# Trip at which the scalar engine copies the transposed expert parameters out of the gate bank in the software-pipelined attention and MoE kernel

A Trainium2 kernel in raw Bass, reviewed for correctness before it was run.

## The reference

~~~python
import numpy as np
import jax
import jax.numpy as jnp
def _softmax(x, axis=-1):
    return jax.nn.softmax(x, axis=axis)
def _gelu(x):
    return jax.nn.gelu(x, approximate=True)
def _silu(x):
    return jax.nn.silu(x)
def _sigmoid(x):
    return jax.nn.sigmoid(x)
def _layernorm(x, axis=-1, eps=1e-05):
    m = jnp.mean(x, axis=axis, keepdims=True)
    v = jnp.var(x, axis=axis, keepdims=True)
    return (x - m) / jnp.sqrt(v + eps)
def _scatter_add(tgt, idx, src, axis=0):
    return tgt.at[idx].add(src)
def _segment_sum(src, seg, n):
    return jax.ops.segment_sum(src, seg, n)
kernel_name = 'mk_adaln_d1_jaxref_r8_6d5e88'
def setup_inputs(seed: int=0):
    np.random.seed(seed)
    _w = jnp.asarray
    def _L0_attn_setup():
        import math
        import jax, jax.numpy as jnp
        import numpy as np
        D = 128
        B, L = (4, 512)
        def _linear(x, W, b):
            return jnp.einsum('bld,ed->ble', x, W) + b
        def _ma_k_activation(x, k=0.02):
            x = x / math.sqrt(x.shape[-1])
            return jax.nn.sigmoid(x * k)
        def _ma_q_activation(x):
            x = -x / math.sqrt(x.shape[-1])
            return -jnp.where(x >= 0, x, 0.02 * x)
        key = jax.random.key(seed)
        ks = jax.random.split(key, 9)
        s = 1.0 / math.sqrt(D)
        return {'x': jax.random.normal(ks[0], (B, L, D), dtype=jnp.float32), 'Wq1': jax.random.uniform(ks[1], (D, D), jnp.float32, -s, s), 'bq1': jax.random.uniform(ks[2], (D,), jnp.float32, -s, s), 'Wk1': jax.random.uniform(ks[3], (D, D), jnp.float32, -s, s), 'bk1': jax.random.uniform(ks[4], (D,), jnp.float32, -s, s), 'Wk2': jax.random.uniform(ks[5], (D, D), jnp.float32, -s, s), 'bk2': jax.random.uniform(ks[6], (D,), jnp.float32, -s, s), 'Wproj': jax.random.uniform(ks[7], (D, D), jnp.float32, -s, s), 'bproj': jax.random.uniform(ks[8], (D,), jnp.float32, -s, s)}
    _L0_attn_in = _L0_attn_setup()
    def _L0_ffn_setup():
        import jax, jax.numpy as jnp
        import numpy as np
        E = 8
        D = 128
        F = 512
        S, B = (256, 2)
        LN_EPS = 1e-05
        def _moe_forward(input_features, centroids, ln_g, ln_b, W1, b1, W2, b2):
            s, b, d = input_features.shape
            x = jnp.swapaxes(input_features, 0, 1).reshape(-1, d)
            logits = x.astype(jnp.float32) @ centroids.astype(jnp.float32).T
            assign = jnp.argmax(logits, axis=-1)
            onehot = jax.nn.one_hot(assign, E, dtype=x.dtype)
            disp = jnp.einsum('te,td->etd', onehot, x)
            mu = disp.mean(-1, keepdims=True)
            var = disp.var(-1, keepdims=True)
            xn = (disp - mu) * jax.lax.rsqrt(var + LN_EPS)
            xn = xn * ln_g[:, None, :] + ln_b[:, None, :]
            h = jax.nn.relu(jnp.einsum('etd,edf->etf', xn, W1) + b1[:, None, :])
            y = jnp.einsum('etf,efd->etd', h, W2) + b2[:, None, :]
            y = disp + y
            out = jnp.einsum('te,etd->td', onehot, y)
            return jnp.swapaxes(out.reshape(b, s, d), 0, 1)
        key = jax.random.key(seed)
        ks = jax.random.split(key, 8)
        scale_in = 1.0 / np.sqrt(D)
        scale_ff = 1.0 / np.sqrt(F)
        return {'input_features': jax.random.normal(ks[0], (S, B, D), dtype=jnp.float32), 'centroids': jax.random.normal(ks[1], (E, D), dtype=jnp.float32) * scale_in, 'ln_g': jnp.ones((E, D), dtype=jnp.float32), 'ln_b': jnp.zeros((E, D), dtype=jnp.float32), 'W1': jax.random.normal(ks[2], (E, D, F), dtype=jnp.float32) * scale_in, 'b1': jax.random.normal(ks[3], (E, F), dtype=jnp.float32) * 0.01, 'W2': jax.random.normal(ks[4], (E, F, D), dtype=jnp.float32) * scale_ff, 'b2': jax.random.normal(ks[5], (E, D), dtype=jnp.float32) * 0.01}
    _L0_ffn_in = _L0_ffn_setup()
    _L0_c = _w((lambda *s: np.random.randn(*s).astype(np.float32) * 0.05)(32, 128))
    _L0_wmod = _w((lambda *s: np.random.randn(*s).astype(np.float32) * 0.05)(128, 6 * 128) * 128 ** (-0.5))
    _d = {'L0_attn_x': _L0_attn_in['x'], 'L0_attn_Wq1': _L0_attn_in['Wq1'], 'L0_attn_bq1': _L0_attn_in['bq1'], 'L0_attn_Wk1': _L0_attn_in['Wk1'], 'L0_attn_bk1': _L0_attn_in['bk1'], 'L0_attn_Wk2': _L0_attn_in['Wk2'], 'L0_attn_bk2': _L0_attn_in['bk2'], 'L0_attn_Wproj': _L0_attn_in['Wproj'], 'L0_attn_bproj': _L0_attn_in['bproj'], 'L0_ffn_centroids': _L0_ffn_in['centroids'], 'L0_ffn_ln_g': _L0_ffn_in['ln_g'], 'L0_ffn_ln_b': _L0_ffn_in['ln_b'], 'L0_ffn_W1': _L0_ffn_in['W1'], 'L0_ffn_b1': _L0_ffn_in['b1'], 'L0_ffn_W2': _L0_ffn_in['W2'], 'L0_ffn_b2': _L0_ffn_in['b2'], 'L0_c': _L0_c, 'L0_wmod': _L0_wmod}
    _x0 = _d['L0_attn_x']
    _d['L0_attn_x'] = jax.random.normal(jax.random.fold_in(jax.random.key(seed), 1), (32, 256, 128), dtype=_x0.dtype)
    del _x0
    return _d
def reference(L0_attn_x, L0_attn_Wq1, L0_attn_bq1, L0_attn_Wk1, L0_attn_bk1, L0_attn_Wk2, L0_attn_bk2, L0_attn_Wproj, L0_attn_bproj, L0_ffn_centroids, L0_ffn_ln_g, L0_ffn_ln_b, L0_ffn_W1, L0_ffn_b1, L0_ffn_W2, L0_ffn_b2, L0_c, L0_wmod):
    def _L0_attn_ref(x, Wq1, bq1, Wk1, bk1, Wk2, bk2, Wproj, bproj):
        import math
        import jax, jax.numpy as jnp
        import numpy as np
        D = 128
        B, L = (4, 512)
        def _linear(x, W, b):
            return jnp.einsum('bld,ed->ble', x, W) + b
        def _ma_k_activation(x, k=0.02):
            x = x / math.sqrt(x.shape[-1])
            return jax.nn.sigmoid(x * k)
        def _ma_q_activation(x):
            x = -x / math.sqrt(x.shape[-1])
            return -jnp.where(x >= 0, x, 0.02 * x)
        V = x
        K = jnp.exp(_linear(x, Wk1, bk1))
        K_cum = jnp.cumsum(K, axis=1) + 1e-06
        S = jnp.cumsum(K * V, axis=1) / K_cum
        Q = jax.nn.sigmoid(_linear(x, Wq1, bq1))
        O_ar = S * Q
        zero = jnp.zeros_like(x[:, :1, :])
        E = jnp.concatenate([zero, V[:, 1:, :] - O_ar[:, :-1, :]], axis=1)
        qk2_in = jnp.concatenate([zero, x[:, :-1, :]], axis=1)
        K2 = _ma_k_activation(_linear(qk2_in, Wk2, bk2))
        S2 = jnp.cumsum(K2 * E, axis=1)
        Q2 = _ma_q_activation(Q)
        Q2 = jnp.concatenate([zero, Q2[:, :-1, :]], axis=1)
        O_ma = S2 * Q2
        return _linear(O_ar + O_ma, Wproj, bproj)
    def _L0_ffn_ref(input_features, centroids, ln_g, ln_b, W1, b1, W2, b2):
        import jax, jax.numpy as jnp
        import numpy as np
        E = 8
        D = 128
        F = 512
        S, B = (256, 2)
        LN_EPS = 1e-05
        def _moe_forward(input_features, centroids, ln_g, ln_b, W1, b1, W2, b2):
            s, b, d = input_features.shape
            x = jnp.swapaxes(input_features, 0, 1).reshape(-1, d)
            logits = x.astype(jnp.float32) @ centroids.astype(jnp.float32).T
            assign = jnp.argmax(logits, axis=-1)
            onehot = jax.nn.one_hot(assign, E, dtype=x.dtype)
            disp = jnp.einsum('te,td->etd', onehot, x)
            mu = disp.mean(-1, keepdims=True)
            var = disp.var(-1, keepdims=True)
            xn = (disp - mu) * jax.lax.rsqrt(var + LN_EPS)
            xn = xn * ln_g[:, None, :] + ln_b[:, None, :]
            h = jax.nn.relu(jnp.einsum('etd,edf->etf', xn, W1) + b1[:, None, :])
            y = jnp.einsum('etf,efd->etd', h, W2) + b2[:, None, :]
            y = disp + y
            out = jnp.einsum('te,etd->td', onehot, y)
            return jnp.swapaxes(out.reshape(b, s, d), 0, 1)
        return _moe_forward(input_features, centroids, ln_g, ln_b, W1, b1, W2, b2)
    x = L0_attn_x
    mod = (_silu(L0_c) @ L0_wmod).reshape(L0_c.shape[0], 6, 1, -1)
    sa, ca, ga, sb, cb, gb = (mod[:, 0], mod[:, 1], mod[:, 2], mod[:, 3], mod[:, 4], mod[:, 5])
    ga = (2 * (ga >= 0) - 1) * jnp.maximum(jnp.abs(ga), 0.25)
    gb = (2 * (gb >= 0) - 1) * jnp.maximum(jnp.abs(gb), 0.25)
    h = _layernorm(x, axis=-1) * (1 + ca) + sa
    x = x + ga * _L0_attn_ref(h, L0_attn_Wq1, L0_attn_bq1, L0_attn_Wk1, L0_attn_bk1, L0_attn_Wk2, L0_attn_bk2, L0_attn_Wproj, L0_attn_bproj)
    h = _layernorm(x, axis=-1) * (1 + cb) + sb
    x = x + gb * _L0_ffn_ref(h, L0_ffn_centroids, L0_ffn_ln_g, L0_ffn_ln_b, L0_ffn_W1, L0_ffn_b1, L0_ffn_W2, L0_ffn_b2)
    return x
_drawn_inputs = setup_inputs
def setup_inputs(seed=0):
    import zlib
    import numpy as np
    out = dict(_drawn_inputs(seed))
    spreads = {'L0_ffn_ln_g': (1.0, 0.2), 'L0_ffn_ln_b': (0.0, 0.475)}
    factors = {'L0_attn_Wq1': 5.511,
     'L0_attn_bq1': 31.653,
     'L0_attn_Wk1': 3.595,
     'L0_attn_bk1': 64.0,
     'L0_attn_Wk2': 64.0,
     'L0_attn_bk2': 64.0,
     'L0_ffn_b1': 33.708,
     'L0_ffn_b2': 22.857}
    for name, (base, spread) in spreads.items():
        noise = np.random.default_rng([zlib.crc32(name.encode()), seed]).standard_normal(out[name].shape)
        drawn = base * np.exp(spread * noise) if base else spread * noise
        out[name] = jnp.asarray(drawn.astype(out[name].dtype))
    for name, factor in factors.items():
        out[name] = (out[name] * factor).astype(out[name].dtype)
    return out
~~~

## The kernel before

This version deadlocked:

~~~text
DeadlockException: Deadlock detected!
simulate(): machine quiescent with 34 timeline(s) still parked — deadlock:
  core 0 I-158: parked on SemWait { wait: SyncWait { sync_type: semaphore, id: 196, ant_name: Some("rows_scattered6"), wait_mode: sem_ge_imm, wait_value: Some(64), wait_reg: None }, receive_overhead_ns: 0 }
  core 0 I-1738: parked on SemWait { wait: SyncWait { sync_type: semaphore, id: 180, ant_name: Some("slots_ready"), wait_mode: sem_ge_imm, wait_value: Some(4), wait_reg: None }, receive_overhead_ns: 8 }
  core 0 I-2878: parked on DeviceAcquire { device: Engine { engine: PE, component: WAIT_STAGE }, role: OTHER, parts: DeviceParts { mask: 65535, mode: 0 } }
  core 0 I-2878: parked on SemWait { wait: SyncWait { sync_type: semaphore, id: 204, ant_name: Some("params_ready"), wait_mode: sem_ge_imm, wait_value: Some(1), wait_reg: None }, receive_overhead_ns: 29 }
  core 0 I-2879: parked on DeviceAcquire { device: Engine { engine: PE, component: WAIT_STAGE }, role: OTHER, parts: DeviceParts { mask: 65535, mode: 0 } }
  core 0 I-2880: parked on DeviceAcquire { device: Engine { engine: PE, component: WAIT_STAGE }, role: OTHER, parts: DeviceParts { mask: 65535, mode: 0 } }
  core 0 I-2881: parked on DeviceAcquire { device: Engine { engine: PE, component: WAIT_STAGE }, role: OTHER, parts: DeviceParts { mask: 65535, mode: 0 } }
  core 0 I-2883: parked on DeviceAcquire { device: Engine { engine: PE, component: WAIT_STAGE }, role: OTHER, parts: DeviceParts { mask: 65535, mode: 0 } }
[cut]
~~~

Parts that the change does not touch are left out, as marked.

~~~python
import math
from contextlib import ExitStack
import numpy as np
import concourse.bass as bass
from concourse import mybir
P = 128
F32 = mybir.dt.float32
BF16 = mybir.dt.bfloat16
I32 = mybir.dt.int32
ALU = mybir.AluOpType
ACT = mybir.ActivationFunctionType
AX = mybir.AxisListType
LN_EPS = 1e-5
CUM_EPS = 1e-6
MA_SLOPE = 0.02
MA_K = 0.02
LN_SCALE = 2.0 ** -44
LN_SHIFT = -44 * 0.6931471805599453
def build_block(nc, x, Wq1, bq1, Wk1, bk1, Wk2, bk2, Wproj, bproj, centroids, ln_g, ln_b,
                W1, b1, W2, b2, cond, wmod, out):
    B, L, D = x.shape
    E, _, F = W1.shape
    T = B * L
    NT = T // P
    CS = 2
    CT = CS * L
    CN = CT // P
    NC = T // CT
    GT = 2 * CN
    NG = NT // GT
    FT = 2 * P
    FS = FT // P
    NJ = T // FT + E - 1
    FC = F // P
    RS = T + FT
    W = D + 1
    RW = W + 2 * D
    NV = 2 + FC
    XR = 8
    RR = 8
    UR = 12
    FR = 9
    IR = 16
    WR = 3
# ... lines 45 to 47 left out
    ISQ = float(D) ** -0.5
    KAPPA = MA_SLOPE * ISQ
    STEPS = NC + 6
# ... lines 51 to 53 left out
    rows_dram = nc.dram_tensor("expert_rows", (E * RS + FT, RW), F32, kind="Internal").ap()
    gates_dram = nc.dram_tensor("gates_rows", (2, B, D), F32, kind="Internal").ap()
    shift_dram = nc.dram_tensor("shift_rows", (3, B, D), BF16, kind="Internal").ap()
    with ExitStack() as ctx:
        def sb(name, shape, dt=F32):
            return ctx.enter_context(nc.sbuf_tensor(name, shape, dt))
        def sem(name):
            return ctx.enter_context(nc.semaphore(name))
# ... lines 62 to 64 left out
        bank = [ctx.enter_context(nc.psum_tensor(f"bank{i}", [P, 512], F32)) for i in range(8)]
# ... lines 66 to 129 left out
        SR = carve([CS, L])
# ... lines 131 to 180 left out
        IN_X = XR * CN * D // (FS * RW)
# ... lines 182 to 526 left out
                    mm = pe.matmul(ps_gate[:, at:at + E], h2T[:, z % 2, t * P:(t + 1) * P], centT[:, :],
                                   start=True, stop=True)
                mm.then_inc(s_lg, 1)
                if z == 6:
                    pe.wait_ge(s_params, 48)
                    for n in range(NV):
                        mm = pe.transpose(ps_gate[:, GT * E + n * E:GT * E + (n + 1) * E],
                                          params[:, n * D:(n + 1) * D], ident[0:E, 0:E])
                    mm.then_inc(s_parp, 1)
            def turn_back(z):
                wait(pe, s_row, z)
                transposed(ps_h, lambda t: h2T[:, z % 2, t * P:(t + 1) * P]).then_inc(s_h2, 1)
            for c in range(-3, NC):
                a, n, q, z = c + 3, c + 2, c + 1, c - 3
                if in_a(z):
                    turn_z(z)
                if in_a(c):
                    wait(pe, s_x1, c)
                    if c == 0:
                        pe.wait_ge(s_mod, 4)
                        pe.wait_ge(s_shift, 16)
                    pe.matmul(ps_proj[:, :], ident[:, :], x_in[:, c % XR, :, :].rearrange("p t d -> p (t d)"),
                              start=True, stop=False)
                    pe.matmul(ps_proj[:, :].rearrange("p (s t d) -> p s t d", s=CS, t=L // P), ones_bf[0:3, :],
                              shift_in[:, CS * c:CS * c + CS, :].unsqueeze(2).to_broadcast([3, CS, L // P, D]),
                              start=False, stop=False)
                    pe.wait_ge(s_Oar, c + 1)
                    pe.wait_ge(s_wg, c + 1)
                    for t in range(CN):
                        s, l = t * P // L, t * P % L
                        pe.matmul(ps_proj[:, t * P:(t + 1) * P], Oar[:, c % 2, s, l:l + P], wg[:, CS * c + s, :],
                                  start=False, stop=False)
                if in_a(z):
                    logits(z)
                    turn_back(z)
                if in_a(n):
                    pe.wait_ge(s_hT, 2 * (n + 1))
                    wait(pe, s_Sc, n)
                    if n == 0:
                        pe.wait_ge(s_wT, 2)
                        pe.wait_ge(s_cent, 1)
                    pe.matmul(ps_k[:, :], wT[:, 0, :], hT[:, n % 3, :, :].rearrange("p s l -> p (s l)"),
                              start=True, stop=True).then_inc(s_kp, 1)
                if in_a(q):
                    wait(pe, s_S2, q)
                    pe.matmul(ps_k2[:, :], wT[:, 2, :], hT[:, q % 3, :, :].rearrange("p s l -> p (s l)"),
                              start=True, stop=True).then_inc(s_k2p, 1)
                    wait(pe, s_M, q)
                    pe.matmul(ps_q[:, :], wT[:, 1, :], hT[:, q % 3, :, :].rearrange("p s l -> p (s l)"),
                              start=True, stop=True).then_inc(s_qp, 1)
                if in_a(c):
                    pe.wait_ge(s_M, c + 1)
                    for t in range(CN):
                        s, l = t * P // L, t * P % L
                        mm = pe.matmul(ps_proj[:, t * P:(t + 1) * P], Mp[:, c % 2, s, l:l + P], wg[:, CS * c + s, :],
                                       start=False, stop=(t == CN - 1))
                    mm.then_inc(s_proj, 1)
                if in_a(a):
                    pe.wait_ge(s_xh, CN * (a + 1))
                    wait(pe, s_hT, 2 * a)
                    wait(pe, s_h2T, 2 * max(0, z + 1))
                    transposed(ps_t, lambda t: xh[:, a % 2, t, :]).then_inc(s_xT, 1)
                g = c - 4
                if g % 2 == 0 and 0 <= g // 2 < NG:
                    ranks(g // 2)
            def hidden(j):
                pe.wait_ge(b_zT, j + 1)
                pe.wait_ge(s_w1[j % WR], 16 * (j // WR + 1))
                wait(pe, b_hidA, j)
                if j == 0:
                    pe.wait_ge(s_x1, NC)
                for f in range(FC):
                    pe.matmul((ps_proj, ps_k2)[f // 2][:, (f % 2) * FT:(f % 2 + 1) * FT],
                              w1_sb[:, j % WR, f * P:(f + 1) * P], zT[:, j % 2, :], start=True, stop=True
                              ).then_inc(b_l1, 1)
            def turn_tile(n, z):
                pe.wait_ge(b_z, FS * (n + 1))
                wait(pe, b_zT, n)
                pe.wait_ge(s_h2T, 2 * z)
                for t in range(FS):
                    mm = pe.transpose(ps_t[:, t * P:(t + 1) * P], bz[:, n % 2, t, :], ident[:, :])
                mm.then_inc(b_zTp, 1)
            def expert_out(o):
                e = expert_of(pe, o)
                k = o % 2
                wait(pe, b_bias, o - 1)
                pe.wait_ge(b_hidA, o + 1)
                for t in range(FS):
                    for f in range(FC):
                        mm = pe.matmul((ps_q, ps_k)[k][:, t * D:(t + 1) * D], hid[:, k, f, t * P:(t + 1) * P],
                                       of_expert(w2_all, e, f * D, (f + 1) * D),
                                       start=(f == 0), stop=(f == FC - 1))
                mm.then_inc(b_y, 1)
            pe.wait_ge(s_experts, 16 * FC)
            turn_z(NC - 3)
            pe.wait_ge(s_planned, 1)
            for j in range(-1, NJ + 1):
                if in_b(j):
                    hidden(j)
                if j == 0:
                    wait(pe, b_zT, 1)
                    turn_z(NC - 2)
                if j == 1:
                    ranks(NG - 2)
                    wait(pe, b_zT, 2)
                    turn_z(NC - 1)
                if j == 4:
                    ranks(NG - 1)
                    pe.wait_ge(s_sm, NG)
                    pe.matmul(ps_rank[:, (NT - 1) * E:], upper[:, :], onehot[:, (NG - 1) % 2, GT - 1, :],
                              start=False, stop=True, skip_group_check=True).then_inc(s_total, 1)
                if in_b(j + 1):
                    turn_tile(j + 1, min(NC - 2 + j + 1, NC))
                if in_b(j - 1):
                    if j - 1 == N1:
                        pe.wait_ge(s_planned, 2)
                    expert_out(j - 1)
                if j <= 1:
                    logits(NC - 2 + j)
                    turn_back(NC - 2 + j)
        @block.scalar
        def _(act):
            act.dma_start(cond_sb[:, :], cond).then_inc(s_cond, 16)
            act.dma_start(wmod_sb[:, :], wmod).then_inc(s_mod_in, 16)
            act.dma_start(cent_raw[:, :], centroids).then_inc(s_cent_in, 16)
            act.wait_ge(s_cond, 16)
            act.activation(cond_th[:, :], cond_sb[:, :], ACT.Tanh, scale=0.5).then_inc(s_th, 1)
            act.wait_ge(s_condp, 1)
            act.activation(condT[:, :], ps_h[:, 0:B], ACT.Copy, scale=0.5).then_inc(s_condT, 1)
            act.wait_ge(s_wTp, 1)
            act.activation(wT[:, 0:3, :], ps_q[:, 0:3 * P].rearrange("p (n d) -> p n d", n=3), ACT.Copy
                           ).then_inc(s_wT, 1)
            act.activation(wT[:, 3, :], ps_q[:, 3 * P:], ACT.Copy, scale=0.25 * KAPPA).then_inc(s_wT, 1)
            act.wait_ge(s_small, 16 * 4)
            act.copy(bias[:, 0:1], bias_raw[:, 0:1]).then_inc(s_bias, 1)
            act.mul(bias[:, 1:2], bias_raw[:, 1:2], 0.5).then_inc(s_bias, 1)
            act.mul(bias[:, 2:3], bias_raw[:, 2:3], 0.5 * MA_K * ISQ).then_inc(s_bias, 1)
            act.wait_ge(s_centp, 1)
            act.activation(centT[:, :], ps_k[:, 0:E], ACT.Copy).then_inc(s_cent, 1)
            act.wait_ge(s_bias, 3)
            act.wait_ge(s_mod, 4)
            act.wait_ge(s_dconst, 11)
            def sum_of(o):
                act.wait_ge(s_proj, o + 1)
                scattered(act, o)
                act.activation(rows[:, o % RR, :, W:W + D], ps_proj[:, :].rearrange("p (t d) -> p t d", t=CN),
                               ACT.Copy).then_inc(s_x1, 1)
            def turned_z(z):
                act.wait_ge(s_zT, z + 1)
                wait(act, s_h2, z - 1)
                for s in range(CS):
                    act.activation(h2T[:, z % 2, s * L:(s + 1) * L], ps_t[:, s * L:(s + 1) * L], ACT.Identity,
                                   bias=mod[:, 2, z * CS + s:z * CS + s + 1],
                                   scale=mod[:, 3, z * CS + s:z * CS + s + 1]).then_inc(s_h2T, 1)
            def rows_of(z):
                act.wait_ge(s_h2, z + 1)
                act.activation(rows[:, z % RR, :, 0:D], ps_h[:, :].rearrange("p (t d) -> p t d", t=CN),
                               ACT.Copy).then_inc(s_row, 1)
            for c in range(-2, NC):
                n, q, z, y, o = c + 2, c + 1, c - 3, c - 2, c - 1
                i = c + 4
                if c == NC - 1:
                    act.preload_act_table_set("natural_log_exp_and_others")
                if in_a(n):
                    act.wait_ge(s_xT, n + 1)
                    wait(act, s_E, n - 2)
                    for s in range(CS):
                        act.activation(hT[:, n % 3, s, :], ps_t[:, s * L:(s + 1) * L], ACT.Identity,
                                       bias=mod[:, 0, n * CS + s:n * CS + s + 1],
                                       scale=mod[:, 1, n * CS + s:n * CS + s + 1]).then_inc(s_hT, 1)
                if in_a(o):
                    sum_of(o)
                if in_a(z):
                    turned_z(z)
                if in_a(q):
                    act.wait_ge(s_Kc, q + 1)
                    wait(act, s_SR, q - 1)
                    act.activation(lnK[:, q % 2, :, :], Kc[:, :, :], ACT.Ln, scale=LN_SCALE, bias=epsk[:, :]
                                   ).then_inc(s_ln, 1)
                kinds = slice(0 if in_a(i) else 1, 2 if in_a(y) else 1)
                if 0 <= c < NC + 2:
                    if in_a(i):
                        act.wait_ge(s_agx, CN * (i + 1))
                    if in_a(y):
                        act.wait_ge(s_agz, CN * (y + 1))
                    act.activation(lnv[:, i, kinds, :], mv[:, i, kinds, :, 1], ACT.Ln, bias=epsv[:, :]
                                   ).then_inc(s_lnv, 1)
                if in_a(q):
                    act.wait_ge(s_ln, q + 1)
                    act.activation(lnK[:, q % 2, :, :], lnK[:, q % 2, :, :], ACT.Exp, scale=-1.0,
                                   bias=lnbias[:, :]).then_inc(s_R, 1)
                if 0 <= c < NC + 2:
                    act.wait_ge(s_lnv, c + 1)
                    act.activation(rstd[:, i, kinds, :], lnv[:, i, kinds, :], ACT.Exp, scale=-0.5
                                   ).then_inc(s_rstd, 1)
                if in_a(n):
                    act.wait_ge(s_kp, n + 1)
                    act.activation(ps_k[:, :], ps_k[:, :], ACT.Exp, bias=bias[:, 0:1]).then_inc(s_K, 1)
                if in_a(z):
                    rows_of(z)
                if c == 10:
                    act.wait_ge(s_parp, 1)
                    act.activation(par[:, :, :], ps_gate[:, GT * E:(GT + NV) * E].rearrange("p (v e) -> p v e", v=NV),
                                   ACT.Copy).then_inc(s_par, 1)
                if in_a(q):
                    act.wait_ge(s_k2p, q + 1)
                    act.activation(ps_k2[:, :], ps_k2[:, :], ACT.Tanh, bias=bias[:, 2:3],
                                   scale=0.5 * MA_K * ISQ).then_inc(s_t2, 1)
                    act.wait_ge(s_qp, q + 1)
                    act.activation(ps_q[:, :], ps_q[:, :], ACT.Tanh, bias=bias[:, 1:2], scale=0.5).then_inc(s_tq, 1)
            def rstd_of(y):
                i = y + 6
                act.wait_ge(s_agz, CN * (y + 1))
                act.activation(lnv[:, i, 1, :], mv[:, i, 1, :, 1], ACT.Ln, bias=epsv[:, :]).then_inc(s_lnv, 1)
                act.wait_ge(s_lnv, y + 3)
                act.activation(rstd[:, i, 1, :], lnv[:, i, 1, :], ACT.Exp, scale=-0.5).then_inc(s_rstd, 1)
            def relu(j, e, f):
                act.wait_ge(b_l1, FC * j + (2, 2, 4, 4)[f])
                r = act.activation(hid[:, j % 2, f, :], (ps_proj, ps_k2)[f // 2][:, (f % 2) * FT:(f % 2 + 1) * FT],
                                   ACT.Relu, bias=par[:, 2 + f, bass.ds(e, 1)])
                if f == FC - 1:
                    r.then_inc(b_hidA, 1)
            act.wait_ge(s_par, 1)
            act.wait_ge(s_planned, 1)
            rstd_of(NC - 2)
            sum_of(NC - 1)
            turned_z(NC - 3)
            for j in range(-2, NJ):
                n, v = j + 1, j + 2
                if in_b(v):
                    act.wait_ge(b_aggr, FS * (v + 1))
                    wait(act, b_rstd, v - 3)
                    act.activation(blnv[:, v % 4, :], bmv[:, v % 4, :, 1], ACT.Ln, bias=epsv[:, :]).then_inc(b_lnv, 1)
                if in_b(j):
                    e = expert_of(act, j)
                    wait(act, b_y, j - 1)
                    relu(j, e, 0)
                    relu(j, e, 1)
                if in_b(v):
                    act.wait_ge(b_lnv, v + 1)
                    wait(act, b_z, FS * (v - 3))
                    act.activation(brstd[:, v % 4, :], blnv[:, v % 4, :], ACT.Exp, scale=-0.5).then_inc(b_rstd, 1)
                if in_b(j):
                    relu(j, e, 2)
                    relu(j, e, 3)
                if j == -1:
                    rstd_of(NC - 1)
                if j in (0, 1):
                    turned_z(NC - 2 + j)
                if in_b(n):
                    if n == N1:
                        act.wait_ge(s_planned, 2)
                    e = expert_of(act, n)
                    act.wait_ge(b_zTp, n + 1)
                    wait(act, b_l1, FC * (n - 1))
                    act.activation(zT[:, n % 2, :], ps_t[:, 0:FT], ACT.Identity, bias=par[:, 1, bass.ds(e, 1)],
                                   scale=par[:, 0, bass.ds(e, 1)]).then_inc(b_zT, 1)
                if -1 <= j <= 1:
                    rows_of(NC - 2 + j)
        @block.vector
        def _(dve):
            dve.memset(seq_mask[:, :], 1.0).then_inc(s_dconst, 1)
            for k in range(2):
                dve.memset(Mp[:, k, :, 0:1], 0.0).then_inc(s_dconst, 1)
            dve.memset(lnbias[:, :], LN_SHIFT + math.log(2.0 / KAPPA)).then_inc(s_dconst, 1)
            dve.memset(epsv[:, :], LN_EPS).then_inc(s_dconst, 1)
            dve.memset(epsk[:, :], CUM_EPS * LN_SCALE).then_inc(s_dconst, 1)
            dve.memset(ones_e[:, :], 1.0).then_inc(s_dconst, 1)
            dve.memset(limit[:, E:E + 1], float(E * RS)).then_inc(s_dconst, 1)
            dve.memset(shift[:, 0:1], float(FT)).then_inc(s_dconst, 1)
            dve.memset(twice_i[:, 0:N1, :], 0).then_inc(s_dconst, 1)
            dve.wait_ge(s_dconst, 1)
            dve.memset(seq_mask[:, :].rearrange("p (s l) -> p s l", s=CS)[:, :, 0:1], 0.0).then_inc(s_dconst, 1)
            def x_stats(a, t):
                if t == 0:
                    dve.wait_ge(s_x[a % XR], 16 * (a // XR + 1))
                    wait(dve, s_agx, CN * a)
                dve.bn_stats(xbn[:, t, :], x_in[:, a % XR, t, :]).then_inc(s_bnx, 1)
            def x_means(a, t):
                if t == 0:
                    dve.wait_ge(s_bnx, CN * (a + 1))
                dve.bn_aggr(mv[:, a, 0, t, :], xbn[:, t, :]).then_inc(s_agx, 1)
            def z_stats(o, t):
                if t == 0:
                    dve.wait_ge(s_x1, o + 1)
                    wait(dve, s_agz, CN * o)
                dve.bn_stats(zbn[:, t, :], rows[:, o % RR, t, W:W + D]).then_inc(s_bnz, 1)
            def z_means(o, t):
                if t == 0:
                    dve.wait_ge(s_bnz, CN * (o + 1))
                dve.bn_aggr(mv[:, o + 6, 1, t, :], zbn[:, t, :]).then_inc(s_agz, 1)
            def route(g, step):
                lg = ps_gate[:, 0:GT * E].rearrange("p (t e) -> p t e", e=E)
                if step == 0:
                    dve.wait_ge(s_lg, 2 * (g + 1))
                    wait(dve, s_rt, 4 * g)
                    dve.tensor_reduce(top[:, :], lg, AX.X, ALU.max).then_inc(s_rt, 1)
                if step == 1:
                    dve.wait_ge(s_rt, 4 * g + 1)
                    dve.tensor_tensor(is_top[:, :, :], lg, top[:, :].unsqueeze(2).to_broadcast([P, GT, E]),
                                      ALU.is_equal).then_inc(s_rt, 1)
                if step == 2:
                    if g == 0:
                        dve.wait_ge(s_iota, 5)
                    dve.wait_ge(s_rt, 4 * g + 2)
                    dve.tensor_tensor(is_top[:, :, :], is_top[:, :, :], expert_no[:, :, :], ALU.mult).then_inc(s_rt, 1)
                if step == 3:
                    dve.wait_ge(s_rt, 4 * g + 3)
                    wait(dve, s_oh, g)
                    dve.tensor_reduce(pick[:, :], is_top[:, :, :], AX.X, ALU.min).then_inc(s_rt, 1)
                if step == 4:
                    dve.wait_ge(s_rt, 4 * g + 4)
                    wait(dve, s_sm, g - 1)
                    wait(dve, s_rank, g - 1)
                    dve.scalar_tensor_tensor(out=onehot[:, g % 2, :, :],
                                             in0=pick[:, :].unsqueeze(2).to_broadcast([P, GT, E]), scalar=-1.0,
                                             in1=expert_no[:, :, :], op0=ALU.min, op1=ALU.is_equal).then_inc(s_oh, 1)
            def place(g, step):
                if step == 0:
                    dve.wait_ge(s_rank, g + 1)
                    dve.wait_ge(s_oh, g + 1)
                    wait(dve, s_slot, g)
                    dve.tensor_tensor(slot_m[:, :, :], ps_rank[:, g * GT * E:(g + 1) * GT * E]
                                      .rearrange("p (t e) -> p t e", e=E), onehot[:, g % 2, :, :],
                                      ALU.mult).then_inc(s_sm, 1)
                if step == 1:
                    dve.wait_ge(s_sm, g + 1)
                    dve.tensor_reduce(slots[:, g * GT:(g + 1) * GT], slot_m[:, :, :], AX.X, ALU.add).then_inc(s_slot, 1)
            def k_sum(q):
                dve.wait_ge(s_K, q + 1)
                wait(dve, s_ln, q)
                dve.tensor_tensor_scan(Kc[:, :, :].rearrange("p s l -> p (s l)"), seq_mask[:, :], ps_k[:, :], 0.0,
                                       ALU.mult, ALU.add).then_inc(s_Kc, 1)
            def kv(q):
                dve.wait_ge(s_hT, 2 * (q + 1))
                dve.wait_ge(s_Kc, q + 1)
                dve.tensor_tensor(ps_k[:, :], ps_k[:, :], hT[:, q % 3, :, :].rearrange("p s l -> p (s l)"),
                                  ALU.mult).then_inc(s_KV, 1)
            def kv_sum(q):
                dve.wait_ge(s_KV, q + 1)
                wait(dve, s_SR, q)
                dve.tensor_tensor_scan(Sc[:, :, :].rearrange("p s l -> p (s l)"), seq_mask[:, :], ps_k[:, :], 0.0,
                                       ALU.mult, ALU.add).then_inc(s_Sc, 1)
            def ratio(c):
                dve.wait_ge(s_R, c + 1)
                dve.wait_ge(s_Sc, c + 1)
                wait(dve, s_Oar, c)
                dve.tensor_tensor(SR[:, :, :], Sc[:, :, :], lnK[:, c % 2, :, :], ALU.mult).then_inc(s_SR, 1)
            def o_ar(c):
                dve.wait_ge(s_tq, c + 1)
                dve.wait_ge(s_SR, c + 1)
                wait(dve, s_proj, c - 1)
                wait(dve, s_E, c - 1)
                dve.scalar_tensor_tensor(out=Oar[:, c % 2, :, :].rearrange("p s l -> p (s l)"), in0=ps_q[:, :],
                                         scalar=1.0, in1=SR[:, :, :].rearrange("p s l -> p (s l)"), op0=ALU.add,
                                         op1=ALU.mult).then_inc(s_Oar, 1)
            def error(c):
                dve.wait_ge(s_Oar, c + 1)
                wait(dve, s_KE, c)
                dve.scalar_tensor_tensor(out=Ep[:, :, 0:L - 1], in0=Oar[:, c % 2, :, 0:L - 1], scalar=-0.25 * KAPPA,
                                         in1=hT[:, c % 3, :, 1:L], op0=ALU.mult, op1=ALU.add).then_inc(s_E, 1)
            def gated_error(c):
                dve.wait_ge(s_E, c + 1)
                dve.wait_ge(s_t2, c + 1)
                k2 = ps_k2[:, :].rearrange("p (s l) -> p s l", s=CS)[:, :, 0:L - 1]
                dve.scalar_tensor_tensor(out=k2, in0=k2, scalar=1.0, in1=Ep[:, :, 0:L - 1], op0=ALU.add,
                                         op1=ALU.mult).then_inc(s_KE, 1)
            def error_sum(c):
                dve.wait_ge(s_KE, c + 1)
                wait(dve, s_M, c)
                dve.tensor_tensor_scan(S2[:, :, :].rearrange("p s l -> p (s l)"), seq_mask[:, :], ps_k2[:, :], 0.0,
                                       ALU.mult, ALU.add).then_inc(s_S2, 1)
            def o_ma(c):
                dve.wait_ge(s_S2, c + 1)
                wait(dve, s_proj, c - 1)
                dve.scalar_tensor_tensor(out=Mp[:, c % 2, :, 1:L + 1], in0=ps_q[:, :].rearrange("p (s l) -> p s l", s=CS),
                                         scalar=1.0, in1=S2[:, :, :], op0=ALU.add, op1=ALU.mult).then_inc(s_M, 1)
            def x_all(a):
                for t in range(CN):
                    x_stats(a, t)
                for t in range(CN):
                    x_means(a, t)
                minus_means(a, True, False)
            def minus_means(i, x, z):
                if x:
                    dve.wait_ge(s_agx, CN * (i + 1))
                if z:
                    dve.wait_ge(s_agz, CN * (i - 5))
                k = slice(0 if x else 1, 2 if z else 1)
                dve.tensor_scalar(negm[:, i, k, :], mv[:, i, k, :, 0], -1.0, None, ALU.mult).then_inc(s_negm, 1)
            x_all(0)
            dve.wait_ge(s_th, 1)
            dve.scalar_tensor_tensor(out=cond_silu[:, :], in0=cond_th[:, :], scalar=1.0, in1=cond_sb[:, :],
                                     op0=ALU.add, op1=ALU.mult).then_inc(s_silu, 1)
            x_all(1)
            dve.wait_ge(s_modp, 1)
            for n in range(4):
                dve.tensor_scalar(mod[:, n, :], ps_proj[:, n * B:(n + 1) * B], float(n % 2), None,
                                  ALU.add).then_inc(s_mod, 1)
            dve.wait_ge(s_gatep, 1)
            dve.tensor_copy(gate_raw[:, :, :], ps_gate[0:B, 0:2 * D].rearrange("p (g d) -> p g d", g=2)
# ... lines 928 to 1237 left out
_INS = ['L0_attn_x', 'L0_attn_Wq1', 'L0_attn_bq1', 'L0_attn_Wk1', 'L0_attn_bk1', 'L0_attn_Wk2', 'L0_attn_bk2',
        'L0_attn_Wproj', 'L0_attn_bproj', 'L0_ffn_centroids', 'L0_ffn_ln_g', 'L0_ffn_ln_b', 'L0_ffn_W1',
        'L0_ffn_b1', 'L0_ffn_W2', 'L0_ffn_b2', 'L0_c', 'L0_wmod']
_OUTS = [((32, 256, 128), 'float32')]
def kernel(**inputs):
# ... lines 1243 to 1248 left out
    for name in _INS:
        a = _np.ascontiguousarray(inputs[name])
        arrays[f"in_{name}_dram"] = a
        args.append(nc.dram_tensor(f"in_{name}_dram", a.shape, _mybir.dt.from_np(a.dtype), kind="ExternalInput").ap())
    for i, (shape, dtype) in enumerate(_OUTS):
        dt = _mybir.dt.from_np(_np.dtype(dtype))
        args.append(nc.dram_tensor(f"out_{i}_dram", shape, dt, kind="ExternalOutput").ap())
# ... lines 1256 to 1260 left out
~~~

## The change

The per-expert layer-norm gains, shifts and first-layer biases are transposed by the tensor engine into spare columns of `ps_gate`. The scalar engine then copies them into `par`, where the expert phase reads them as scales and biases. The change moves that copy one trip of the scalar loop earlier, to `c == 9`. That is the trip whose `z` is 6, the chunk after whose logits the transposes are issued.

~~~diff
--- before.py
+++ after.py
@@ -723,9 +723,9 @@
                     act.wait_ge(s_kp, n + 1)
                     act.activation(ps_k[:, :], ps_k[:, :], ACT.Exp, bias=bias[:, 0:1]).then_inc(s_K, 1)
                 if in_a(z):
                     rows_of(z)
-                if c == 10:
+                if c == 9:
                     act.wait_ge(s_parp, 1)
                     act.activation(par[:, :, :], ps_gate[:, GT * E:(GT + NV) * E].rearrange("p (v e) -> p v e", v=NV),
                                    ACT.Copy).then_inc(s_par, 1)
                 if in_a(q):
~~~

## The check

The check is the build for the chip, then a run in the instruction-level simulator with its race detector on. The run must end, and the outputs must be finite and agree with the reference within bounds. The ways it can end:

A. it passes
B. a data race: two accesses to the same memory (SBUF, PSUM or DRAM) that nothing orders, a PSUM bank conflict among them
C. a semaphore race: a wait that different increments can meet, or an increment or clear that is not ordered with a wait and can change what the wait sees
D. deadlock or hang: instructions wait on each other for ever, whether the build finds the cycle, the simulator stops, or the run times out
E. NaN or inf turns up in an output or on the way
F. wrong values: finite, but they differ from the reference by more than the check allows
G. a read of memory that was never written or still holds another tile's data, or an access out of bounds
H. the build refuses the kernel: no space, an operand or instruction that the hardware rules do not allow, or a check of the builder such as low-precision accumulation
I. the chip stops the program with an error

## The review, before the run

**Sizes.** T = 8192, NC = 16, CN = 4, GT = 8, NG = 8, E = 8, NV = 6. In `ps_gate`, columns 0:64 hold logits and columns 64:112 hold the transposed parameters, all in one bank.

**Old hang.** The report shows PE parked on `params_ready >= 1`, which fits `s_par`, since `s_params` is waited at 48. That wait lies in an omitted part. The best reading is the head of `logits(7)`, guarding the bank before PE writes it again. On PE, `z = c - 3`, so this is trip 10. In the old version ACT at c = 10 ran `rows_of(7)` first, which needs `s_h2 >= 8`. Only `turn_back(7)` raises that, and it follows `logits(7)` on PE. PE waited for ACT's `s_par` while ACT waited for PE's `s_h2`. The parked wait `slots_ready >= 4` agrees, since group 3 needs chunk 7's logits.

**New order.**
- PE, c = 9: `logits(6)`, the six transposes with `s_parp`, then `turn_back(6)` raising `s_h2` to 7.
- ACT, c = 9: `rows_of(6)` needs `s_h2 >= 7`, then `act.wait_ge(s_parp, 1)`. The transposes precede `turn_back(6)` in PE order, so that wait is already met.
- `s_par` then rises with no need of `logits(7)`, so PE passes at c = 10.

ACT work ahead of the copy in trip 9 is also reachable. `s_kp >= 12` comes from PE's K matmul for n = 11, right after `turn_back(6)`. `turned_z(6)` needs `turn_z(6)`, at the head of PE trip 9. The copy precedes the tanh pair, which waits on PE work that does not use `s_par`.

**Gate bank.** The Trainium skill's PSUM page says two engines on one bank and quadrant collide even at different columns.
- PE writes, then ACT reads: ordered by `s_parp` on the last transpose.
- ACT reads, then PE writes logits for chunk 7: ordered by `s_par`.
- DVE's next logits read, `route(3)`, needs `s_lg >= 8`, so it follows `logits(7)` and the ACT copy.
- `route(2)` reads must end before `logits(6)`. That guard is omitted from view and unchanged.

**Counts and shapes.** `z == 6`, `c == 9` and the `s_parp` and `s_par` increments each occur once. The source is 48 columns, rearranged to `[P, 6, 8]`, matching `par`. `ident[0:E, 0:E]` suits an eight-partition input. The final `act.wait_ge(s_par, 1)` orders the self-written `par` before the expert phase.

**Phase after trip 10.** The old run never got there, so it deserves more suspicion than the edit.
- Statistics: `s_lnv` is 16 after c = 15, and `rstd_of(14)` and `rstd_of(15)` wait for 17 and 18. The largest index is 21, and `STEPS` is 22.
- `ps_t`: `turn_tile` waits for `b_zT` and for `s_h2T` of 28, 30 and 32. ACT supplies these through `turned_z(13)`, `(14)` and `(15)` in matching order.
- `h2T`: `turned_z(15)` needs `s_h2 >= 14`, from `turn_back(13)` at PE j = -1.
- Hidden banks: `pe.wait_ge(s_x1, NC)` covers the last `ps_proj` read and, through `s_M` and `s_S2`, the last `ps_k2` read. `relu` waits for both halves of a bank.
- `zT`: tile n waits for `FC * (n - 1)` on `b_l1`, correct for two buffers.
- Ranks: trips through c = 14 cover groups 0 to 5, and j = 1 and j = 4 cover groups 6 and 7 after their logits.

**Least trusted place.** The split plan around `N1` is least certain. ACT waits at j for statistics of tile j + 2, while PE issues the total only at j = 4, after `hidden(4)`. That works only if `N1` is at least 6, and its value is not shown. Gather, scatter and planning are also mostly hidden. Nothing visible contradicts them, and the edit does not alter them.

**Numerics.** The copied values are unchanged, so this edit adds no rounding or uninitialised read.

Chances: A 0.69, B 0.08, C 0.03, D 0.11, E 0.01, F 0.05, G 0.02, H 0.005, I 0.005.

Forecast: A

## The result

The version passed the check.

## Why

Two runs differ only in `if c == 10:` against `if c == 9:`. The first stopped with `DeadlockException: Deadlock detected!` and the second passed. The placement of the copy into `par` decided the outcome.

**The old order.** On PE, `z = c - 3`, so trip 9 runs `logits(6)`, with the six transposes and `s_parp`, then `turn_back(6)`. Trip 10 runs `logits(7)`, `turn_back(7)`, and then the K matmul for n = 12, which raises `s_kp` to 13. On ACT, trip 10 has `act.wait_ge(s_kp, n + 1)` for n = 12, then `rows_of(7)`, and only then the copy that raises `s_par`.

The report shows PE's I-2878 parked on `params_ready` at 1. Taken as `s_par`, and placed ahead of or inside `logits(7)`, that wait comes before the K matmul of the same trip. PE then waits for a copy that ACT reaches only after `s_kp >= 13`, and PE raises that count only after its own wait. ACT cannot pass the `s_kp` wait, so it does not reach `rows_of(7)`. `slots_ready` parked at 4 agrees, because `route(3)` needs `s_lg >= 8`, which needs `logits(7)`.

**The new order.** On ACT, trip 9 has `s_kp >= 12`, then `rows_of(6)` with `s_h2 >= 7`, then `act.wait_ge(s_parp, 1)`. PE's trip 9 issues the transposes before `turn_back(6)` and before the K matmul for n = 11. The `s_parp` wait is therefore covered by the time ACT arrives, and `s_par` needs nothing from PE's trip 10.

**A slip the other way (not run).** With `c == 8`, ACT would wait for the transposes before its tanh pair for q = 9, which raises `s_tq` to 10. `o_ar(9)` needs that count. PE's `pe.wait_ge(s_Oar, c + 1)` at c = 9 needs `o_ar(9)`, and it stands before `logits(6)`. The cycle would close again, so at this spot in the loop body neither neighbouring trip works.

**The gate bank.** The transposes end before ACT reads, through `mm.then_inc(s_parp, 1)` and the wait on it. PE's wait on `params_ready` keeps `logits(7)` from writing the bank while ACT reads. DVE reads next in `route(3)`, after `logits(7)`, so after the copy. With the copy in trip 9, PE's `s_Oar` wait in trip 10, which stands before `logits(7)`, also follows ACT's tanh pair for q = 10, which is issued after the copy.

**Counts.** The transposes and the copy each run once. The source is 48 columns, viewed as six by eight. `act.wait_ge(s_par, 1)` before the expert phase orders the reads of `par`, and that phase is the same in both versions.

**What stays open.** The line that holds PE's wait, the guard between `route(2)` and `logits(6)`, the storage of `par` and the value of `N1` lie in parts left out. The pass shows that they hold in this run. The cut list does not print the wait on which ACT was parked.

## On a chip

The simulated run checks the semaphore order, data races with PSUM bank conflicts among them, and the values, all under its own model. A chip run, not shown, would still have to confirm that no two engines meet in a PSUM bank and quadrant, which the Trainium skill's PSUM page says raises an error and is not arbitrated. That page and the semaphores around `ps_gate` are the basis for naming this as the point to watch.

## The review in hindsight

The forecast was right. The deciding step was the trip count on both engines: the transposes sit in PE's trip 9 ahead of `turn_back(6)`, so at `c == 9` the wait on `s_parp` is already covered and `s_par` rises without `logits(7)`.

One step was imprecise. The review says that ACT "at c = 10 ran `rows_of(7)` first, which needs `s_h2 >= 8`". An earlier wait in the same ACT trip already blocks. `act.wait_ge(s_kp, n + 1)` with n = 12 needs 13, and PE raises that only after `logits(7)` and `turn_back(7)`. The cycle and the verdict stay the same, but moving the copy just above `rows_of` in trip 10 would not have helped.

Besides the trip that had failed, the review tested only the trip chosen. Trying `c == 8` through `s_tq`, `s_Oar` and `logits(6)` would have shown that the correct trip is bounded on both sides. Its doubt about `N1` rested on lines left out and was marked as such.

## What to carry to other kernels

When a one-off step moves between trips of a software pipeline, write out both engines' instruction order for that trip and its neighbours. The step's producer must not depend on anything that stands after the step, and the step must come before any wait that the blocked engine can satisfy only after its own wait on the step.

Find the first blocking wait ahead of the step, not merely the nearest. When a bank is shared by several engines, confirm that the read is still fenced on both sides after the move.
